# A change to a kernel

A Trainium2 kernel in Tile. Each change is traced through the code before it is run; then its result is given, and at the end why.

## The inputs

The reference program's inputs, by name, type and shape:

~~~text
r_user_embedding: float32 [1024, 128]
r_item_historical_embedding: float32 [1024, 100, 128]
r_item_embedding: float32 [1024, 128]
r_mask: int32 [1024, 100]
r_sequential_length: int32 [1024]
L0_rec_gru_Wih: float32 [384, 128]
L0_rec_gru_Whh: float32 [384, 128]
L0_rec_gru_bih: float32 [384]
L0_rec_gru_bhh: float32 [384]
L0_rec_att_W0: float32 [80, 512]
L0_rec_att_b0: float32 [80]
L0_rec_att_W1: float32 [40, 80]
L0_rec_att_b1: float32 [40]
L0_rec_att_W2: float32 [1, 40]
L0_rec_att_b2: float32 [1]
L0_rec_aug_Wr: float32 [128, 256]
L0_rec_aug_br: float32 [128]
L0_rec_aug_Wu: float32 [128, 256]
L0_rec_aug_bu: float32 [128]
L0_rec_aug_Wh: float32 [128, 256]
L0_rec_aug_bh: float32 [128]
L0_rec_ph_W0: float32 [200, 640]
L0_rec_ph_b0: float32 [200]
L0_rec_ph_W1: float32 [80, 200]
L0_rec_ph_b1: float32 [80]
L0_rec_ph_W2: float32 [1, 80]
L0_rec_ph_b2: float32 [1]
~~~

## The kernel

This version passes the check below. Parts that the changes do not touch are left out, as marked.

~~~python
from contextlib import ExitStack
import concourse.bass as bass
import concourse.tile as tile
from concourse import mybir
from concourse.bass import ts
from concourse.masks import make_identity
from concourse._compat import with_exitstack
F32 = mybir.dt.float32
BF16 = mybir.dt.bfloat16
I32 = mybir.dt.int32
U8 = mybir.dt.uint8
AF = mybir.ActivationFunctionType
ALU = mybir.AluOpType
AX = mybir.AxisListType
PSUM = bass.MemoryType.PSUM
DRAM = bass.MemoryType.DRAM
P = 128
B = 1024
T = 100
HB = 512
NH = B // HB
NG = B // P
GH = HB // P
R = 32
KH = HB // R
NK = B // R
A0, A1 = 80, 40
M0, M1 = 200, 80
MC = 100
QA, QB = (2, 3), (3, 2)
# ... lines 31 to 34 left out
SC = tuple(R * b + A1 - R for b in QB)
# ... lines 36 to 39 left out
ENDS = (*range(8, 81, 8), 86, 90, 93, 96, 98, T)
G = 4
WHOLE = 1
READ = [G] * WHOLE + [2 * G] * ((T - WHOLE * G) // (2 * G))
READ += [T - sum(READ)] * (sum(READ) < T)
FIRST = [sum(READ[:q]) for q in range(len(READ))]
AHEAD = 2
GATHER = 70
EIGHTH, LEAST = 8, R
ONE = 72
LINES = (((0, 2, 38), (16, 8, 41)), ((0, 40, 41),))
ROOM = [
# ... lines 52 to 54 left out
ALIVE = [[min(HB, 2 * -(-r // (2 * EIGHTH))) for r in room] for room in ROOM] + [[HB] * T]
WIDTHS = [[max(LEAST, n) for n in alive] for alive in ALIVE]
FREE_BANK, EARLY_BANKS, LATE_BANKS = 6, (2, 5, 6, 0), (3, 4, 1)
PR = P // NH
BQ = B // (P // R)
HALF_TIME = T // 2
@with_exitstack
def kernel_body(ctx: ExitStack, tc: tile.TileContext, a: dict, out: bass.AP):
    nc = tc.nc
    const = ctx.enter_context(tc.tile_pool(name="const", bufs=1))
    dram = ctx.enter_context(tc.tile_pool(name="dram", bufs=1, space=DRAM))
    keys_d = [
        dram.tile([B, n * P] if q < WHOLE else [NK * P, n * R], F32, name=f"keys_d{q}")
        for q, n in enumerate(READ)
    ]
    mask_d = dram.tile([T, B], BF16, name="mask_d")
    inv_d = dram.tile([B, 2], I32, name="inv_d")
    over_d = dram.tile([1, 1], I32, name="over_d")
    att_d = [dram.tile([T, HB], F32, name=f"att_d{i}") for i in range(NH)]
    pooled_d = [
        dram.tile([B, n], F32, name=f"pooled_d{j}") for j, n in enumerate((R, P - R))
    ]
    rlen_d = dram.tile([NG, P], F32, name="rlen_d")
    part_d = dram.tile([B, M0], F32, name="part_d")
    early_d = dram.tile([B, 1], F32, name="early_d")
    def load(name, shape, src=None, dt=F32):
        t = const.tile(shape, dt, name=name)
        nc.sync.dma_start(out=t, in_=a[name] if src is None else src)
        return t
    ident = const.tile([P, P], F32, name="ident")
    item = const.tile([P, B], F32, name="item")
    hist = const.tile([P, B], F32, name="hist")
    pooled = const.tile([P, NK, R], F32, name="pooled")
    idx = const.tile([P, GH, NH * 2], I32, name="idx")
    idx_k = const.tile([P, KH, NH], I32, name="idx_k")
    idx_p = const.tile([P, HB // PR], I32, name="idx_p")
    h_all = const.tile([P, NH, HB], F32, name="h_all")
    h3 = [h_all[:, i, :] for i in range(NH)]
    mid = ctx.enter_context(tc.tile_pool(name="mid", bufs=2))
    kx = ctx.enter_context(tc.tile_pool(name="kx", bufs=NH))
    later = {}
    def gather(dst, src, g, i):
        nc.gpsimd.indirect_dma_start(
            out=dst,
            out_offset=None,
            in_=src,
            in_offset=bass.IndirectOffsetOnAxis(ap=idx[:, g, 2 * i : 2 * i + 1], axis=0),
        )
    rows = {}
    def load_rows(q, i, width, tiles):
        n = READ[q]
        if q < WHOLE:
            r = rows[q, i] = tiles.tile([P, GH, n * P], F32, tag="once", name="rows")
# ... lines 108 to 112 left out
        some = [
            tiles.tile([P, KH // parts, n * R], F32, tag=tag, name="rows") for _ in range(parts)
        ]
        rows[q, i] = some
# ... lines 117 to 119 left out
    def load_row(q, i, k):
        some = rows[q, i]
        part, at = divmod(k, KH // len(some))
        r = some[part]
        if later.get("pace") is not None:
            nc.gpsimd.tensor_copy(r[:, at, 0:1], later["pace"])
        nc.gpsimd.indirect_dma_start(
            out=r[:, at, :],
            out_offset=None,
            in_=keys_d[q],
            in_offset=bass.IndirectOffsetOnAxis(ap=idx_k[:, k, i : i + 1], axis=0),
        )
    def all_of(steps):
        for _ in steps:
            pass
    def gru_phase(pools):
        wih = const.tile([P, 3, P], F32, name="wih")
        nc.sync.dma_start(out=wih, in_=a["wih"])
        xp = pools.enter_context(tc.tile_pool(name="xp", bufs=8))
        x_first = xp.tile([P, HB], F32, name="x")
# ... lines 140 to 142 left out
        x_second = xp.tile([P, HB], F32, name="x")
# ... lines 144 to 146 left out
        pre = pools.enter_context(tc.tile_pool(name="pre", bufs=1))
        brz = const.tile([P, 2], F32, name="brz")
        nc.gpsimd.memset(hist, 0.0)
        table = pre.tile([P, 1], F32, name="table")
        nc.scalar.activation(table, hist[:, 0:1], AF.Sigmoid)
        wk, wkq, wq, w12, bm = [], [], [], [], []
        for i in range(NH):
            for l, n in ((wk, "wk"), (wkq, "wkq"), (wq, "wq"), (w12, "w12_")):
                l.append(const.tile([P, P], F32, name=f"{n}{i}"))
                nc.gpsimd.memset(l[i], 0.0)
            bm.append(const.tile([P, 1], F32, name=f"bm{i}"))
            nc.gpsimd.memset(bm[i], 0.0)
        s_bs = []
        for j in range(2 * NH):
            s_bs.append(const.tile([P, HB], F32, name=f"s_b{j}"))
            nc.gpsimd.memset(s_bs[j], 0.0)
        q0 = pre.tile([P, B], F32, name="q0")
        hp = pools.enter_context(tc.tile_pool(name="hp", bufs=5))
        wp = pools.enter_context(tc.tile_pool(name="wp", bufs=2))
        sp = pools.enter_context(tc.tile_pool(name="sp", bufs=2))
        kp = pools.enter_context(tc.tile_pool(name="kp", bufs=3 * NH))
        ps = pools.enter_context(tc.tile_pool(name="ps", bufs=6, space=PSUM))
        pa = pools.enter_context(tc.tile_pool(name="pa", bufs=2, space=PSUM))
        idle = wp.tile([P, HB], F32, tag="kq", name="idle", bufs=2 * NH)
        nc.vector.memset(idle, 0.0)
        for _ in range(2):
            p = pa.tile([P, HB], F32, tag="a", name="pd")
# ... lines 174 to 193 left out
        def item_part():
            for i in range(NH):
                pq = ps.tile([P, HB], F32, tag="g", name="pq")
                nc.tensor.matmul(
                    pq, lhsT=wq[i], rhs=item[:, ts(i, HB)], start=True, stop=True
                )
                nc.scalar.activation(q0[:, ts(i, HB)], pq, AF.Identity, bias=bm[i])
        def load_later():
            once = dict(tag="once")
            mask_ti = mid.tile([T, B], I32, name="mask_ti", **once)
# ... lines 204 to 208 left out
            mask_tb = mid.tile([T, B], BF16, name="mask_tb", **once)
# ... lines 210 to 212 left out
            on = pre.tile([P, NK, T], U8, name="on")
            later["on"] = on
            for i in reversed(range(NH)):
                mask_i = mid.tile([P, KH, T], I32, name="mask_i", **once)
# ... lines 217 to 225 left out
            len_i = pre.tile([P, NG], I32, name="len_i")
            nc.sync.dma_start(out=len_i, in_=a["len_i"].rearrange("(g p) -> p g", p=P))
            step_i = pre.tile([P, T], I32, name="step_i")
            nc.gpsimd.iota(step_i, pattern=[[1, T]], base=0, channel_multiplier=0)
            ids = pre.tile([P, NG, 2], I32, name="ids")
            nc.gpsimd.iota(ids[:, :, 0], pattern=[[P, NG]], base=0, channel_multiplier=1)
            rooms = []
            for j, lines in enumerate(LINES):
                rooms.append(pre.tile([1, T], I32, name=f"room_i{j}"))
# ... lines 235 to 243 left out
            length = pre.tile([P, NG], F32, name="length")
            nc.scalar.copy(length, len_i)
            step = pre.tile([P, T], F32, name="step")
            nc.scalar.copy(step, step_i)
            own = pre.tile([P, NG], F32, name="own")
            nc.scalar.copy(own, ids[:, :, 0])
            room = []
            for j, room_i in enumerate(rooms):
                room.append(pre.tile([1, T], F32, name=f"room{j}"))
                nc.scalar.copy(room[-1], room_i)
            yield
            alive = mid.tile([P, NG, T], F32, name="alive", **once)
# ... lines 256 to 261 left out
            ones = pre.tile([P, 1], F32, name="ones")
            nc.gpsimd.memset(ones, 1.0)
            rlen = pre.tile([P, NG], F32, name="rlen")
            nc.vector.reciprocal(rlen, length)
            nc.sync.dma_start(out=rlen_d.rearrange("g p -> p g"), in_=rlen)
            len_r = mid.tile([P, B], I32, name="len_r", **once)
            nc.sync.dma_start(out=len_r, in_=a["len_i"].partition_broadcast(P))
            yield
            count = ps.tile([1, T], F32, tag="g", name="count")
# ... lines 271 to 274 left out
            over = pre.tile([1, len(LINES)], F32, name="over")
# ... lines 276 to 286 left out
            over_i = pre.tile([1, 1], I32, name="over_i")
# ... lines 288 to 290 left out
            order = mid.tile([P, B], F32, name="order", **once)
            nc.scalar.copy(order, len_r)
            yield
            row = mid.tile([P, B], F32, name="row", **once)
# ... lines 295 to 306 left out
            r3 = pre.tile([P, 1], F32, name="r3")
            quarter = pre.tile([P, 1], F32, name="quarter")
# ... lines 309 to 317 left out
            place = pre.tile([P, NG], F32, name="place")
# ... lines 319 to 326 left out
            rank = pre.tile([P, NG], F32, name="rank")
            rank_i = pre.tile([P, NG], I32, name="rank_i")
            for g in range(NG):
                above = mid.tile([P, B], F32, name="above", **once)
# ... lines 331 to 358 left out
            place_i = pre.tile([P, KH, NH, 2], I32, name="place_i")
            len_k = pre.tile([P, NK], I32, name="len_k")
# ... lines 361 to 371 left out
            last = pre.tile([P, NK], F32, name="last")
            nc.scalar.copy(last, len_k)
            column = pre.tile([P, R], F32, name="column")
            nc.vector.tensor_scalar(column, step[:, :R], quarter, None, ALU.add)
            yield
            used = pre.tile([P, NK, R], U8, name="used")
# ... lines 378 to 402 left out
        class Half:
            def __init__(self, i):
                self.i = i
                self.cols = ts(i, HB)
                self.ks = ts(i, KH)
                self.h = {}
                self.mv = self.copy = None
                self.first = {}
                self.todo = []
                self.x = {0: x_second if i else x_first}
                self.m = {}
                self.kt = {}
                self.s_bs = s_bs[i::NH]
            def load(self, t, again=False):
                if t or again:
                    x = xp.tile([P, HB], F32, name="x")
                    nc.sync.dma_start(out=x, in_=a["hist_x"][t][:, self.cols])
                    self.x[t] = x
            def load_mask(self, t):
                m = xp.tile([P, HB], BF16, name="m")
                nc.sync.dma_start(
                    out=m, in_=mask_d[t, self.cols].partition_broadcast(P)
                )
                self.m[t] = m
            def history(self, t):
                acc = hist[:, self.cols]
                x, m = self.x[t], self.m.pop(t)
                d = wp.tile([P, HB], F32, tag="kw", name="xm")
                nc.gpsimd.tensor_mul(d, x, m)
                nc.gpsimd.tensor_add(acc, acc, d)
            def gru(self, t, after_gate, after_sum):
                x = self.x[t]
                h = self.h[t - 1] if t else hist[:, self.cols]
                hn = hp.tile([P, HB], F32, tag="h", name="hn")
                self.h[t] = hn
                def gate(g, parts):
                    p = ps.tile([P, HB], F32, tag="g", name=f"ps{g}")
                    for j, (w, v) in enumerate(parts):
                        for q in range(P // R):
                            nc.tensor.matmul(
                                p[ts(q, R), :],
                                lhsT=w[:, g, ts(q, R)],
                                rhs=v,
                                start=(j == 0),
                                stop=(j == len(parts) - 1),
                            )
                    return p
                both = ((wih, x), (whh, h)) if t else ((wih, x),)
                pr = gate(0, both)
                r = wp.tile([P, HB], F32, tag="r", name="r")
                nc.scalar.activation(r, pr, AF.Sigmoid, bias=brz[:, 0:1])
# ... lines 454 to 456 left out
                pi = gate(2, ((wih, x),))
                pz = gate(1, both)
                u = wp.tile([P, HB], F32, tag="u", name="u")
                if t:
                    nc.vector.scalar_tensor_tensor(
# ... lines 462 to 464 left out
                        in1=r,
                        op0=ALU.add,
                        op1=ALU.mult,
                    )
# ... lines 469 to 474 left out
                d = wp.tile([P, HB], F32, tag="d", name="d")
                nc.vector.tensor_sub(d, h, pi)
                nc.vector.tensor_mul(d, pz, d)
                nc.vector.tensor_add(pi, pi, d)
                self.copy = hn, pi
                if t == T - 1 and self.i:
                    self.keep()
                kq = wp.tile([P, HB], F32, tag="kq", name="kq", bufs=2 * NH)
                nc.vector.tensor_mul(kq, pi, item[:, self.cols])
                self.first[t] = hn, kq
            def keep(self):
                if self.copy is not None:
                    nc.scalar.copy(*self.copy)
                    self.copy = None
            def transpose(self, t):
                q, n = divmod(t, G)
                h = self.h.pop(t) if t < T - 1 else self.h[t]
                if n == 0:
                    self.kt[q] = (kx if q % 4 == 1 else kp).tile(
                        [P, KH, G, R], F32, tag="kt", name="kt"
                    )
                kt = self.kt[q]
                nc.vector.transpose(kt[:, :, n, :], h.rearrange("p (k r) -> p k r", r=R))
                if q < WHOLE:
                    to = keys_d[q][self.cols, :].rearrange(
                        "(k r) (n a c) -> n a r k c", r=R, n=G, c=R
                    )
                    for p in range(P // R):
                        nc.sync.dma_start(
                            out=to[n, p], in_=kt[p * R : (p + 1) * R, :, n, :]
                        )
                elif n == G - 1 and t < T - 1:
                    self.store(q)
            def store(self, q):
                row, part = divmod(q - WHOLE, 2)
                nc.sync.dma_start(
                    out=keys_d[WHOLE + row].rearrange("(k p) m -> p k m", p=P)[
                        :, self.ks, ts(part, G * R)
                    ],
                    in_=self.kt[q].rearrange("p k n c -> p k (n c)"),
                )
            def pool(self, count, eng):
                while count and self.todo:
                    e, n, t = self.todo.pop(0)
                    count -= t is not None
                    acc = pooled[:, self.ks, :]
                    psum = eng is nc.vector and e[1] is not None
                    w = e[psum][:, self.ks, n].unsqueeze(2).to_broadcast(acc.shape)
                    if t is None:
                        eng.tensor_mul(acc, acc, w)
                        continue
                    k = self.kt[t // G][:, :, t % G, :]
                    if t == 0:
                        eng.tensor_mul(acc, k, w)
                    else:
                        if psum:
                            d = blocked(banks["kw"])
                        else:
                            d = wp.tile([P, KH, R], F32, tag="kw", name="kw")
                        eng.tensor_mul(d, k, w)
                        eng.tensor_add(acc, acc, d)
                    if t is not None and t % G == G - 1:
                        del self.kt[t // G]
            def load_features(self):
                self.rlen = xp.tile([P, HB], F32, tag="x", name="rlen")
                nc.sync.dma_start(
                    out=self.rlen,
                    in_=rlen_d.rearrange("g p -> (g p)")[self.cols].partition_broadcast(P),
                )
                self.user = xp.tile([P, HB], F32, tag="x", name="user")
                nc.sync.dma_start(out=self.user, in_=a["user"][:, self.cols])
            def cross_features(self):
                acc = hist[:, self.cols]
                nc.gpsimd.tensor_mul(acc, acc, self.rlen)
                self.cross = xp.tile([P, HB], F32, tag="x", name="cross")
                nc.gpsimd.tensor_mul(self.cross, item[:, self.cols], acc)
            def features(self, g):
                if g == 0:
                    self.part = kp.tile([P, GH, M0], F32, tag="kt", name="part")
                b = slice(self.i * HB + g * P, self.i * HB + (g + 1) * P)
                comb = (
                    self.user[:, ts(g, P)], item[:, b], hist[:, b], self.cross[:, ts(g, P)]
                )
                p = banks["f"][g % 2][:, :M0]
                for c, v in enumerate(comb):
                    nc.tensor.matmul(
# ... lines 561 to 566 left out
                yield
                nc.scalar.copy(self.part[:, g, :], p)
                if g == GH - 1:
                    nc.sync.dma_start(
                        out=part_d[self.cols, :].rearrange("(g p) f -> p g f", p=P),
                        in_=self.part,
                    )
                yield
        def blocked(t):
            return t.rearrange("p (k r) -> p k r", r=R)
        halves = [Half(i) for i in range(NH)]
        left = {}
        banks = {}
        def attend(t):
            p = left[t] = [pa.tile([P, HB], F32, tag="a", name="pm") for _ in halves]
            old = [half.mv if t else hist[:, half.cols] for half in halves]
            k_rows = slice(0 if t <= T else 2 * R, P)
            def pack(i, q, w, v, start, stop):
                s = ts(q, R)
                nc.tensor.matmul(p[i][s, :], lhsT=w[:, s], rhs=v, start=start, stop=stop)
            def first(i, q, j):
                if t < T:
                    w = (wk, wkq)[j][i]
                    pack(i, q, w, halves[i].first[t][j], j == 0 and q != QB[i], j == 1)
            def more(i, q):
                pack(i, q, w12[i][k_rows, :], old[i][k_rows, :], True, q == QA[i] or t >= T)
            for turn in range(2 * NH):
                i, j = divmod(turn, 2)
                for q in range(2):
                    first(i, q, j)
                if i == 0:
                    for q in range(2, P // R):
                        more((QA, QB)[j].index(q), q)
                else:
                    for q in range(2, P // R):
                        first(QB.index(q), q, j)
        blocks = [0, *ENDS]
        soft = {"stages": [], "exp": None, "j": 0}
        def take(t):
            if t < 0:
                return
            p = left.pop(t)
            rows = slice(0 if t < T else 2 * R, P)
            sums = []
            for half in halves:
                if t < T:
                    sums.append(wp.tile([P, HB], F32, name="f"))
                    nc.vector.tensor_add(sums[-1], p[half.i], q0[:, half.cols])
            for half in halves:
                half.mv = wp.tile([P, HB], F32, name="mv", bufs=4)
                to, of, bias = half.mv[rows, :], p[half.i][rows, :], bm[half.i][rows, :]
                if t < T:
                    nc.scalar.activation(to, sums[half.i], AF.Relu)
                else:
                    nc.scalar.activation(to, of, AF.Relu, bias=bias)
            s, j = t - 2, soft["j"]
            if s < 0:
                return
            for half in halves:
                nc.sync.dma_start(
                    out=s_bs[NH * (j % 2) + half.i].rearrange("(p r) f -> p r f", r=R)[
                        :, s - blocks[j], :
                    ],
                    in_=half.mv[SC[half.i] : SC[half.i] + 1, :]
                    .unsqueeze(1)
                    .to_broadcast([1, P // R, HB]),
                )
            if s == blocks[j + 1] - 1:
                softmax()
        def softmax():
            j = soft["j"]
            b0, b1 = blocks[j], blocks[j + 1]
            n, last = b1 - b0, b1 == T
            rows = n + (1 if j else 0)
            on = later["on"][:, :, b0:b1]
            top_old, den_old = soft.get("top"), soft.get("den")
            e = sp.tile([P, NK, 2 * G + 1], F32, name="e", bufs=3)
            both = e, None
            if banks:
                b = banks["e"].pop()
                both = e, b[:, : NK * (G + 1)].rearrange("p (k n) -> p k n", n=G + 1)
                e = both[1]
                top_n, den_n = (b[:, NK * m : NK * (m + 1)] for m in range(G + 1, G + 3))
            top = sp.tile([P, NK], F32, name="top", bufs=3)
            den = sp.tile([P, NK], F32, name="den", bufs=3)
            if both[1] is None:
                top_n, den_n = top, den
            soft.update(j=j + 1, top=top, den=den, e=both)
            def scores(i):
                ks = ts(i, KH)
                if banks:
                    pt = blocked(banks["pt"])
                else:
                    pt = pa.tile([P, KH, R], F32, tag="a", name="pt")
                nc.vector.transpose(
                    pt, s_bs[NH * (j % 2) + i].rearrange("p (k r) -> p k r", r=R)
                )
                nc.vector.tensor_mul(e[:, ks, :n], pt[:, :, :n], on[:, ks, :])
            def tops():
                scores(1)
                nc.vector.tensor_reduce(top_n, e[:, :, :n], AX.X, ALU.max)
                if j:
                    nc.vector.tensor_max(top, top_n, top_old)
                    nc.vector.tensor_sub(e[:, :, n], top_old, top_n)
                    if both[1] is not None:
                        nc.vector.tensor_scalar_min(e[:, :, n], e[:, :, n], 0.0)
                nc.vector.tensor_sub(
                    e[:, :, :n], e[:, :, :n], top.unsqueeze(2).to_broadcast([P, NK, n])
                )
                soft["exp"] = exponents
            def exponents():
                nc.scalar.activation(e[:, :, :rows], e[:, :, :rows], AF.Exp)
            def sums():
                nc.vector.tensor_mul(e[:, :, :n], e[:, :, :n], on)
                nc.vector.tensor_reduce(den_n, e[:, :, :n], AX.X, ALU.add)
                if j:
                    old = sp.tile([P, NK], F32, name="old")
                    nc.vector.tensor_mul(old, den_old, e[:, :, n])
                    nc.vector.tensor_add(den, den_n, old)
                if last:
                    nc.vector.reciprocal(den, den)
                    nc.vector.tensor_mul(
                        e[:, :, :rows],
                        e[:, :, :rows],
                        den.unsqueeze(2).to_broadcast([P, NK, rows]),
                    )
                if both[1] is not None:
                    nc.vector.tensor_copy(both[0][:, :, :rows], e[:, :, :rows])
                for half in halves:
                    if j:
                        half.todo.append((both, n, None))
                    half.todo += [(both, t - b0, t) for t in range(b0, b1)]
            soft["stages"] += [lambda: scores(0), tops, sums]
        def stage(count=1):
            for _ in range(count):
                if soft["stages"]:
                    soft["stages"].pop(0)()
        def exponents():
            if soft["exp"] is not None:
                soft["exp"]()
                soft["exp"] = None
        def nothing():
            pass
        rest = load_later()
        early = [load_rows(0, i, HB, mid) for i in range(NH)]
        more_early = load_rows(1, 0, HB, kx)
        def gather_early(n):
            for _ in range(n):
                next(more_early)
        late, again, early_from = 6, 24, 84
        for s in range(T):
# ... lines 718 to 721 left out
            def loads():
                for half in halves:
                    for m in range(1, AHEAD + 1) if s == 0 else (AHEAD,):
                        if s + m < T:
                            half.load(s + m)
                            if s + m >= late:
                                half.load_mask(s + m)
                    if s == T - AHEAD:
                        half.load_features()
                if more_history and due == 0:
                    halves[i].load(n, again=True)
                    halves[i].load_mask(n)
            def after_gate():
                halves[1].keep()
                if s:
                    take(s - 2)
                loads()
            staged = None
            for half in halves:
                half.gru(
                    s,
                    after_gate if half.i == 0 else halves[0].keep,
                    (lambda: half.transpose(s - 1)) if s else nothing,
                )
                if half.i == 0:
                    staged = bool(soft["stages"])
                    stage(0 if last else 1)
            exponents()
            if s == 0:
                attention_weights()
# ... lines 752 to 757 left out
            for n_x in range(s + (s > early_from), min(s + (s >= early_from), T - 1) + 1):
                for half in halves:
                    if n_x >= late:
                        half.history(n_x)
            for half in halves:
                if last:
                    half.cross_features()
            if s == T - 2:
                gather_early(4)
            for half in halves:
                half.pool(2 if len(half.todo) > 7 or s >= 92 else 1, nc.gpsimd)
                if s >= GATHER:
                    next(early[half.i], None)
            if more_history and due == 2:
                halves[i].history(n)
        all_of(rest)
        b = [ps.tile([P, HB], F32, tag="g", name="last") for _ in range(6)]
        banks.update(e=[b[0], b[5]], kw=b[4], pt=b[3], f=[b[1], b[2]])
        features = [half.features(g) for half in halves for g in range(GH)]
        def some(*these):
            for f in these:
                next(features[f])
        gather_early(4)
        some(0, 1)
        take(T - 2)
        attend(T - 1)
        stage(2)
        weights = soft["e"][0]
        exponents()
        some(0, 1)
        some(2, 3)
        take(T - 1)
        some(2, 3)
        attend(T)
        some(4)
        for half in halves:
            half.transpose(T - 1)
        stage()
        n = ENDS[-3] - ENDS[-4] + 1
        copy = banks["e"][0][:, : NK * n].rearrange("p (k n) -> p k n", n=n)
        nc.vector.tensor_copy(copy, weights[:, :, :n])
        for half in halves:
            half.todo = [
                ((w[0], copy if w[0] is weights else None), n, t) for w, n, t in half.todo
            ]
        halves[0].pool(T, nc.gpsimd)
        halves[1].pool(1, nc.vector)
        stage()
        take(T)
        some(4)
        attend(T + 1)
        some(5, 6)
        stage()
        take(T + 1)
        exponents()
        some(5, 6)
        some(7)
        for half in halves:
            half.store((T - 1) // G)
        halves[1].pool(T, nc.vector)
        stage()
        gather_early(3)
        halves[0].pool(T, nc.gpsimd)
        some(7)
        stage(2)
        exponents()
        stage()
        halves[0].pool(T, nc.gpsimd)
        halves[1].pool(T, nc.vector)
        gather_early(3)
        for half in reversed(halves):
            t = blocked(s_bs[NH * (soft["j"] % 2) + half.i])
            nc.vector.tensor_mul(t, later["used"][:, half.ks, :], pooled[:, half.ks, :])
            first, others = (
                d[half.cols, :].rearrange("(k r) (p c) -> p r k c", r=R, c=R) for d in pooled_d
            )
            nc.sync.dma_start(out=first[0], in_=t[:R])
            later["att", half.i] = [
                (others[p - 1], t[p * R : (p + 1) * R]) for p in range(1, P // R)
            ]
        for to, t in later["att", 1]:
            nc.sync.dma_start(out=to, in_=t)
    def augru_phase(pools, widths, alive):
        qp = pools.enter_context(tc.tile_pool(name="qp3", bufs=4 * NH))
        fp = pools.enter_context(tc.tile_pool(name="fp3", bufs=NH))
        wp = pools.enter_context(tc.tile_pool(name="wp3", bufs=3))
        sp = pools.enter_context(tc.tile_pool(name="sp3", bufs=2))
        kp = pools.enter_context(tc.tile_pool(name="kp3", bufs=4))
        minus = [wp.tile([P, P], F32, name=f"minus{j}", bufs=1) for j in range(2)]
        one = min((t for t in range(T) if widths[t] <= ONE), default=T)
        sums = {}
        ps = [
            pools.enter_context(tc.tile_pool(name=f"ps3_{n}", bufs=1, space=PSUM))
            for n in range(7)
        ]
        pa = pools.enter_context(tc.tile_pool(name="pa3", bufs=1, space=PSUM))
        wr, wu, wh = later["wr"], later["wu"], later["wh"]
        keys, att, opened, resets, states = {}, {}, {}, {}, {}
        later["pace"] = None
        ring = [*LATE_BANKS, *EARLY_BANKS]
        def bank(name, n=None):
            if n is None:
                n = ring.pop(0)
                ring.append(n)
            return ps[n].tile([P, HB], F32, tag="g", name=name)
        def first_step(i):
            k = keys.pop((0, i))
            gates = []
            for j, (n, f) in enumerate((("u", AF.Sigmoid), ("h", AF.Tanh))):
                if j:
                    p = pa.tile([P, HB], F32, tag="a", name=f"p{n}")
                else:
                    p = bank(f"p{n}", FREE_BANK)
                nc.tensor.matmul(p, lhsT=later["w" + n][:, 1, :], rhs=k, start=True, stop=True)
                gate = fp.tile([P, HB], F32, name=f"first_{n}")
                nc.scalar.activation(gate, p, f, bias=later["b" + n])
                gates.append(gate)
            return gates
        def gather_weights(i):
            r = wp.tile([P, GH, P], F32, tag="att_r", name="att_r", bufs=2)
            for g in range(GH):
                gather(r[:, g, :R], pooled_d[0], g, i)
            return r
        def gather_more():
            for i in range(NH):
                for g in range(GH):
                    r = sorted_rows[i][:, g, R:]
                    nc.gpsimd.tensor_copy(r[:, 0:1], later["pace"])
                    gather(r, pooled_d[1], g, i)
                    yield
        def weight_row(t, i, p):
            for g in range(GH):
                nc.tensor.matmul(
                    p[:, ts(g, P)],
                    lhsT=sorted_rows[i][:, g, t : t + 1].to_broadcast([P, P]),
                    rhs=ident,
                    start=True,
                    stop=True,
                )
        def first_state(i, p):
            weight_row(0, i, p)
            u, h = gates[i]
            nc.vector.tensor_mul(p, p, u)
            nc.vector.tensor_mul(h3[i], p, h)
        def first_weights(i, p):
            weight_row(1, i, p)
            at = att[1, i] = wp.tile([P, HB], F32, name="at", bufs=6)
            nc.scalar.copy(at, p)
        def store_weights(i, p, t0=0, t1=R):
            n = t1 - t0
            for g in range(GH):
                nc.tensor.transpose(p[:n, ts(g, P)], sorted_rows[i][:, g, t0:t1], ident)
            rows_t = wp.tile([P, HB], F32, tag="att_t", name="att_t", bufs=2)
            nc.vector.tensor_copy(rows_t[:n, :], p[:n, :])
            nc.sync.dma_start(out=att_d[i][t0:t1], in_=rows_t[:n, :])
            if t0 == 0:
                load_att(2, i)
        def load_att(t, i):
            w = widths[t]
            if t >= one and i:
                at = att.pop((t, 0))
            else:
                at = wp.tile([P, HB], F32, name="at", bufs=6)
            att[t, i] = at
            if t >= one:
                at = at[:, ts(i, P)]
            nc.sync.dma_start(
                out=at[:, :w], in_=att_d[i][t, :w].partition_broadcast(P)
            )
        def load_key(t, i, n=None):
            q = max(j for j, first in enumerate(FIRST) if first <= t)
            w, m, r = widths[t], t - FIRST[q], rows[q, i]
            if t >= one and i:
                k = keys.pop((t, 0))
            else:
                k = qp.tile([P, HB], F32, name="k3")
            keys[t, i] = k
            if t >= one:
                k = k[:, ts(i, P)]
            if q < WHOLE:
                p = pa.tile([P, HB], F32, tag="a", name="pk3") if n is None else bank("pk3", n)
                for g in range(-(-w // P)):
                    nc.tensor.transpose(p[:, ts(g, P)], r[:, g, ts(m, P)], ident)
                nc.scalar.copy(k[:, :w], p[:, :w])
            else:
                w, n = -(-w // R), KH // len(r)
                for j, part in enumerate(r):
                    u = min(w - j * n, n)
                    if u > 0:
                        nc.vector.transpose(
                            k.rearrange("p (k r) -> p k r", r=R)[:, j * n : j * n + u, :],
                            part[:, :u, ts(m, R)],
                        )
        def open_gates(t, i, banks=(None,) * 3):
            k = keys.pop((t, i))[:, : widths[t]]
            for m, name, n in zip((wr, wh, wu), ("pr", "ph", "pu"), banks):
                p = opened[t, i, name] = bank(name, n)[:, : widths[t]]
                nc.tensor.matmul(p, lhsT=m[:, 1, :], rhs=k, start=True, stop=False)
        def close_gate(t, i, name, m, v):
            p = opened.pop((t, i, name))
            nc.tensor.matmul(p, lhsT=m[:, 0, :], rhs=v, start=False, stop=True)
            return p
        def open_state(t, i):
            r, u, rest = resets.pop((t, i))
            ph = close_gate(t, i, "ph", wh, r)
            c = wp.tile([P, HB], F32, name="c3")[:, : widths[t]]
            nc.scalar.activation(c, ph, AF.Tanh, bias=later["bh"])
            states[i] = u, c, rest, h3[i][:, : widths[t]]
        def half_step(t, i):
            w, h = widths[t], h3[i][:, : widths[t]]
            before, after = ((t - 1, 1), (t, 1)) if i == 0 else ((t, 0), (t + 1, 0))
            if before in resets:
                open_state(*before)
            pr = close_gate(t, i, "pr", wr, h)
            pu = close_gate(t, i, "pu", wu, h)
            nc.scalar.activation(pr, pr, AF.Sigmoid, bias=later["br"])
            nc.scalar.activation(pu, pu, AF.Sigmoid, bias=later["bu"])
            state = states.pop(1 - i, None)
            if state is not None:
                nc.vector.tensor_mul(state[0], state[0], state[1])
            r = wp.tile([P, HB], F32, name="r3")[:, :w]
            nc.vector.tensor_mul(r, h, pr)
            if state is not None:
                nc.vector.tensor_sub(state[3], state[0], state[2])
            if t == 1 and i == 0:
                store_weights(0, pa.tile([P, HB], F32, tag="a", name="pw"))
                first_state(1, spare)
            elif t == 1:
                first_weights(1, spare)
            nc.vector.tensor_mul(pu, pu, att.pop((t, i))[:, :w])
            rest = wp.tile([P, HB], F32, name="rest")[:, :w]
            nc.vector.scalar_tensor_tensor(
                out=rest, in0=pu, scalar=1.0, in1=h, op0=ALU.subtract, op1=ALU.mult
            )
            later["pace"] = rest[:, 0:1]
            resets[t, i] = r, pu, rest
            if after[0] < min(T, one) and (*after, "pr") not in opened:
                open_gates(*after)
            elif after[0] == one < T:
                open_both(one, "pr", "pu", "ph")
            if t == 1 and i:
                store_weights(1, spare)
            if t + 2 < T:
                load_att(t + 2, i)
            if t == FIRST[1] - 1:
                load_key(t + 1, i)
            if FIRST[1] - 2 < t < T - 2:
                load_key(t + 2, i)
        def both(tile, w, step=None):
            step = step or w
            return tile[:, : NH * step].rearrange("p (i w) -> p i w", i=NH)[:, :, :w]
        def open_both(t, *names):
            w = widths[t]
            for name in names:
                p = opened[t, name] = bank(name)
                m = {"pr": wr, "ph": wh, "pu": wu}[name]
                nc.tensor.matmul(
                    both(p, w), lhsT=m[:, 1, :], rhs=both(keys[t, 1], w, P),
                    start=True, stop=False,
                )
        def add_both(t, name, m, v, stop):
            w = widths[t]
            nc.tensor.matmul(
                both(opened[t, name], w), lhsT=m, rhs=v[:, :, :w], start=False, stop=stop
            )
        def whole_step(t):
            w = widths[t]
            h = h_all[:, :, :w]
            last = sums.pop(t - 1, None)
            if last is None:
                add_both(t, "pr", wr[:, 0, :], h, True)
                add_both(t, "pu", wu[:, 0, :], h, True)
            else:
                c, rest, old = last
                add_both(t, "pr", wr[:, 0, :], c, True)
                add_both(t, "pu", wu[:, 0, :], c, True)
                nc.vector.tensor_sub(old, c, rest)
            pr, pu = (both(opened.pop((t, name)), w) for name in ("pr", "pu"))
            nc.scalar.activation(pr, pr, AF.Sigmoid, bias=later["br"])
            nc.scalar.activation(pu, pu, AF.Sigmoid, bias=later["bu"])
            if t + 1 < T:
                open_both(t + 1, "pr", "pu")
            if t + 2 < T:
                load_key(t + 2, 0)
            tile = wp.tile([P, HB], F32, name="r3")
            r = both(tile, w)
            nc.vector.tensor_mul(r, h, pr)
            nc.vector.tensor_mul(pu, pu, both(att.pop((t, 1)), w, P))
            later["pace"] = tile[:, 0:1]
            rest = both(wp.tile([P, HB], F32, name="rest"), w)
            nc.vector.scalar_tensor_tensor(
                out=rest, in0=pu, scalar=1.0, in1=h, op0=ALU.subtract, op1=ALU.mult
            )
            add_both(t, "ph", wh[:, 0, :], r, True)
            c = both(wp.tile([P, HB], F32, name="c3"), w)
            nc.scalar.activation(
                c, both(opened.pop((t, "ph")), w), AF.Tanh, bias=later["bh"]
            )
            if t + 1 < T:
                open_both(t + 1, "ph")
                add_both(t + 1, "pr", minus[0], rest, False)
                add_both(t + 1, "pu", minus[1], rest, False)
            if t + 2 < T:
                load_key(t + 2, 1)
                for i in range(NH):
                    load_att(t + 2, i)
            nc.vector.tensor_mul(c, pu, c)
            sums[t] = c, rest, h
        def last_state(i):
            u, c, rest, h = states.pop(i)
            nc.vector.tensor_mul(u, u, c)
            nc.vector.tensor_sub(h, u, rest)
        def predict(g, last=False):
# ... lines 1071 to 1073 left out
            def of_pool(name):
                return bank(name) if last else pa.tile([P, HB], F32, tag="a", name=name)
            def rows_of(out_ap, in_ap, o, i):
                nc.gpsimd.indirect_dma_start(
                    out=out_ap,
                    out_offset=o and bass.IndirectOffsetOnAxis(ap=idx_p[:, g : g + 1], axis=0),
                    in_=in_ap,
                    in_offset=i and bass.IndirectOffsetOnAxis(ap=idx_p[:, g : g + 1], axis=0),
                )
            part = sp.tile([P, M0], F32, tag=f"part_{tag}", name="part3")
            rows_of(part, part_d, None, True)
            yield
            f0 = sp.tile([MC, n, P], F32, name="f0")
            p0 = [of_pool("p0") for _ in range(n if last else 1)]
            p0 = [p0[j if last else 0][:MC, ts(0 if last else j, P)] for j in range(n)]
            def of_part(j):
                nc.tensor.matmul(
                    p0[j], lhsT=part[:, ts(j, MC)], rhs=ident, start=True, stop=False
                )
            def of_state(j, i):
                nc.tensor.matmul(
                    p0[j][:, ts(i, PR)],
                    lhsT=m0[:, 4, ts(j, MC)],
                    rhs=h3[i][:, ts(g, PR)],
                    start=False,
                    stop=i == NH - 1,
                )
            if last and one < T:
                for j in range(n):
                    of_part(j)
                yield
                for j in range(n):
                    nc.tensor.matmul(
                        p0[j].rearrange("p (i r) -> p i r", i=NH),
                        lhsT=m0[:, 4, ts(j, MC)],
                        rhs=h_all[:, :, ts(g, PR)],
                        start=False,
                        stop=True,
                    )
# ... lines 1113 to 1137 left out
            f1 = sp.tile([M1, P], F32, name="f1")
# ... lines 1139 to 1143 left out
            y = sp.tile([P, 1], F32, name="y")
# ... lines 1145 to 1163 left out
        def last_places():
            own = sp.tile([P, 1], F32, name="own3", bufs=1)
            nc.gpsimd.tensor_copy(own, idx_p[:, 0:1])
            later["places"] = []
            for i in range(NH):
                row = wp.tile([P, HB], F32, tag="att_r", name="places", bufs=2)
                nc.gpsimd.iota(
                    row,
                    pattern=[[1, HB]],
# ... lines 1173 to 1175 left out
                )
                nc.gpsimd.tensor_scalar(row, row, own, None, ALU.is_equal)
                later["places"].append(row)
        def earlier_results():
            later["all_y"] = wp.tile([P, BQ], F32, tag="att_t", name="all_y", bufs=2)
            nc.sync.dma_start(
                out=later["all_y"],
                in_=early_d.rearrange("(q c) o -> q (o c)", c=BQ)
                .unsqueeze(1)
                .to_broadcast([P // R, R, BQ]),
            )
        def gathers(q):
            for i in range(NH):
                yield from load_rows(q, i, widths[FIRST[q]], kp)
        def spread(q):
            ahead = 3 if widths[FIRST[q]] > HB // 2 else 4
            n = NH * -(-widths[FIRST[q]] // R)
            return spread_over(n, NH * (FIRST[q] - FIRST[q - 1] + 1 - ahead))
        def spread_over(n, slots):
            done = [-(-j * n // slots) for j in range(slots + 1)]
            return [b - a for a, b in zip(done, done[1:])]
        for i in range(NH):
            load_key(0, i, (None, FREE_BANK)[i])
        gates = [first_step(i) for i in range(NH)]
        for i in range(NH):
            load_key(1, i, (FREE_BANK, None)[i])
        for to, t in later["att", 0]:
            nc.scalar.dma_start(out=to, in_=t)
        sorted_rows = [gather_weights(i) for i in range(NH)]
        for k in range(14, KH):
            load_row(1, 0, k)
        for i in range(NH):
            load_key(2, i, (FREE_BANK, None)[i])
        open_gates(1, 1, EARLY_BANKS)
        open_gates(1, 0, LATE_BANKS)
        for i in range(NH):
            load_key(3, i)
        spare = bank("spare", EARLY_BANKS[-1])
        first_state(0, pa.tile([P, HB], F32, tag="a", name="first"))
        first_weights(0, spare)
        ahead = load_rows(1, 1, widths[FIRST[1]], kp)
        due = spread_over(-(-widths[FIRST[1]] // R), NH * (FIRST[1] - 2))
        more = gather_more()
        jobs, final = [], None
        for t in range(1, T):
            if t == one:
                open_state(t - 1, 1)
                last_state(1)
            if t + 1 in FIRST[1:-1]:
                all_of(ahead)
                ahead, due = gathers(FIRST.index(t + 1) + 1), spread(FIRST.index(t + 1) + 1)
            for i in range(NH):
                if t < one:
                    half_step(t, i)
                elif i == 0:
                    whole_step(t)
                for _ in range(due.pop(0) if due else 0):
                    next(ahead, None)
                if t > FIRST[1]:
                    next(more, None)
                if t == FIRST[2]:
                    store_weights(i, pa.tile([P, HB], F32, tag="a", name="pw"), R, T)
                for n, job in enumerate(list(jobs)):
                    job[0] += 1
                    if n == 0 and job[0] > 2 * G and next(job[1], job) is job:
                        jobs.remove(job)
            left = alive[t + 1] if t + 1 < T else 0
            for g in range(1, HB // PR):
# ... lines 1244 to 1250 left out
            if t == HALF_TIME:
                last_places()
                for m, to in zip((wr, wu), minus):
                    nc.gpsimd.tensor_scalar_mul(to, m[:, 0, :], -1.0)
        for _, job in jobs:
            all_of(job)
# ... lines 1257 to 1268 left out
    def augru(n):
        with ExitStack() as pools, tc.manual_schedule():
            augru_phase(pools, WIDTHS[n], ALIVE[n])
# ... lines 1272 to 1279 left out
def _laid_out(np, r):
    def blocks(w, k):
        return w.reshape(w.shape[0], k, -1).transpose(2, 1, 0)
    def gates(w):
        return w.reshape(3, P, P).transpose(2, 0, 1)
    w = {k[len("L0_rec_") :]: v for k, v in r.items() if k.startswith("L0_rec_")}
    d = {
        "hist_x": r["r_item_historical_embedding"].transpose(1, 2, 0),
        "user": r["r_user_embedding"].T,
        "item": r["r_item_embedding"].T,
        "mask": r["r_mask"],
        "mask_ti": r["r_mask"].T,
# ... lines 1292 to 1316 left out
def kernel(**inputs):
# ... lines 1318 to 1321 left out
    from concourse.bass_utils import run_bass_kernel_spmd as _run
    nc = _bacc.Bacc("TRN2", target_bir_lowering=False, num_devices=1)
    arrays, args = {}, {}
    laid = _laid_out(_np, {k: _np.asarray(v) for k, v in inputs.items()})
    for name, v in laid.items():
        arrays[f"in_{name}"] = v
        args[name] = nc.dram_tensor(
            f"in_{name}", v.shape, _mybir.dt.from_np(v.dtype), kind="ExternalInput"
        ).ap()
    out = nc.dram_tensor("out_0", (B,), F32, kind="ExternalOutput").ap()
# ... lines 1332 to 1336 left out
~~~

## The check

Each version is built for the chip and then run in the instruction-level simulator with its race detector on. The run must end, and the outputs must be finite and agree with the reference within bounds. A version can fail by a data race, a semaphore race, a deadlock, NaN or inf, wrong values, a read of memory that it has not written, or a refusal by the build. The simulator fills memory that was never written with NaN and refuses most reads of bytes that still belong to an earlier tile. Tile gives a tile its slot at its first write; tiles of one tag take their slots in the order in which the code first writes them, while other ready work may be reordered; a deadlock over slots is found when the kernel is built. The race detector takes semaphore waits and drains, with what follows from them, as order. Queue order serves between TensorE's matmuls and transposes, except in the row-tile case below; on another engine it does not order a compute instruction's write after an earlier compute instruction's read, whatever the distance. It also counts as data races, when nothing orders them, two engines on one PSUM bank and 32-partition quadrant, reads included; two matmuls from different row tiles of one tiling mode into one bank and quadrant; and two Pool instructions in which different Q7 cores both read or both write the same 16 partitions, the cores being counted from each operand's start partition. A wait on an engine's compute instruction covers its earlier compute instructions. Most reads of SBUF or PSUM bytes last written under another tensor's name are refused, padding included.

## Change 1, to the kernel above

~~~diff
--- before.py
+++ after.py
@@ -588,7 +588,15 @@
                 if t < T:
                     w = (wk, wkq)[j][i]
                     pack(i, q, w, halves[i].first[t][j], j == 0 and q != QB[i], j == 1)
+            def query(i, *groups):
+                for q in groups:
+                    pack(i, q, wq[i], item[:, halves[i].cols], False, False)
             def more(i, q):
+                if j and T - 2 <= t < T:
+                    query(i, 0, 1)
+                    if i:
+                        query(1, QB[1])
+                        query(0, QB[0])
                 pack(i, q, w12[i][k_rows, :], old[i][k_rows, :], True, q == QA[i] or t >= T)
             for turn in range(2 * NH):
                 i, j = divmod(turn, 2)
@@ -609,13 +617,13 @@
             rows = slice(0 if t < T else 2 * R, P)
             sums = []
             for half in halves:
-                if t < T:
+                if t < T - 2:
                     sums.append(wp.tile([P, HB], F32, name="f"))
                     nc.vector.tensor_add(sums[-1], p[half.i], q0[:, half.cols])
             for half in halves:
                 half.mv = wp.tile([P, HB], F32, name="mv", bufs=4)
                 to, of, bias = half.mv[rows, :], p[half.i][rows, :], bm[half.i][rows, :]
-                if t < T:
+                if t < T - 2:
                     nc.scalar.activation(to, sums[half.i], AF.Relu)
                 else:
                     nc.scalar.activation(to, of, AF.Relu, bias=bias)
@@ -678,10 +686,17 @@
                 nc.scalar.activation(e[:, :, :rows], e[:, :, :rows], AF.Exp)
             def sums():
                 nc.vector.tensor_mul(e[:, :, :n], e[:, :, :n], on)
-                nc.vector.tensor_reduce(den_n, e[:, :, :n], AX.X, ALU.add)
+                f, old = e, None
+                if banks and both[1] is None:
+                    b = banks["e"][0]
+                    f = soft["copy"] = b[:, : NK * rows].rearrange("p (k n) -> p k n", n=rows)
+                    old = b[:, HB - NK :]
+                    nc.vector.tensor_copy(f, e[:, :, :rows])
+                nc.vector.tensor_reduce(den_n, f[:, :, :n], AX.X, ALU.add)
                 if j:
-                    old = sp.tile([P, NK], F32, name="old")
-                    nc.vector.tensor_mul(old, den_old, e[:, :, n])
+                    if old is None:
+                        old = sp.tile([P, NK], F32, name="old")
+                    nc.vector.tensor_mul(old, den_old, f[:, :, n])
                     nc.vector.tensor_add(den, den_n, old)
                 if last:
                     nc.vector.reciprocal(den, den)
@@ -785,17 +800,15 @@
         weights = soft["e"][0]
         exponents()
         some(0, 1)
-        some(2, 3)
+        some(2)
         take(T - 1)
-        some(2, 3)
+        some(2)
         attend(T)
-        some(4)
+        some(3)
         for half in halves:
             half.transpose(T - 1)
         stage()
-        n = ENDS[-3] - ENDS[-4] + 1
-        copy = banks["e"][0][:, : NK * n].rearrange("p (k n) -> p k n", n=n)
-        nc.vector.tensor_copy(copy, weights[:, :, :n])
+        copy = soft["copy"]
         for half in halves:
             half.todo = [
                 ((w[0], copy if w[0] is weights else None), n, t) for w, n, t in half.todo
@@ -804,21 +817,22 @@
         halves[1].pool(1, nc.vector)
         stage()
         take(T)
-        some(4)
+        some(3)
         attend(T + 1)
-        some(5, 6)
+        some(4, 5)
         stage()
+        exponents()
         take(T + 1)
-        exponents()
-        some(5, 6)
-        some(7)
+        some(4, 5)
+        some(6, 7)
+        halves[1].pool(1, nc.vector)
+        stage()
+        halves[0].pool(T, nc.gpsimd)
+        gather_early(2)
+        halves[1].pool(2, nc.vector)
+        some(6, 7)
         for half in halves:
             half.store((T - 1) // G)
-        halves[1].pool(T, nc.vector)
-        stage()
-        gather_early(3)
-        halves[0].pool(T, nc.gpsimd)
-        some(7)
         stage(2)
         exponents()
         stage()
@@ -835,8 +849,6 @@
             later["att", half.i] = [
                 (others[p - 1], t[p * R : (p + 1) * R]) for p in range(1, P // R)
             ]
-        for to, t in later["att", 1]:
-            nc.sync.dma_start(out=to, in_=t)
     def augru_phase(pools, widths, alive):
         qp = pools.enter_context(tc.tile_pool(name="qp3", bufs=4 * NH))
         fp = pools.enter_context(tc.tile_pool(name="fp3", bufs=NH))
@@ -1199,10 +1211,8 @@
         gates = [first_step(i) for i in range(NH)]
         for i in range(NH):
             load_key(1, i, (FREE_BANK, None)[i])
-        for to, t in later["att", 0]:
-            nc.scalar.dma_start(out=to, in_=t)
         sorted_rows = [gather_weights(i) for i in range(NH)]
-        for k in range(14, KH):
+        for k in range(13, KH):
             load_row(1, 0, k)
         for i in range(NH):
             load_key(2, i, (FREE_BANK, None)[i])
@@ -1225,6 +1235,9 @@
                 all_of(ahead)
                 ahead, due = gathers(FIRST.index(t + 1) + 1), spread(FIRST.index(t + 1) + 1)
             for i in range(NH):
+                if t == FIRST[1] - 2:
+                    for to, of in later["att", i]:
+                        nc.sync.dma_start(out=to, in_=of)
                 if t < one:
                     half_step(t, i)
                 elif i == 0:
~~~

### Trace

**Step 1. The hunks.**
- `attend`: new `query` packs `wq[i]` × `item` into `p[i]` quadrants with `start=False`. It is called from `more` when `j and T - 2 <= t < T`.
- `take`: for t = 98 and 99 the add of `q0` goes away, and Relu reads PSUM with `bias=bm`.
- `sums`: one block's exponents are copied to `banks["e"][0]`, and `old` takes columns 480–511 there.
- Tail: `some`, `pool`, `exponents` and `gather_early` are reordered; `copy = soft["copy"]`.
- The `later["att", i]` stores move to sync at `t == FIRST[1] - 2`.
- `load_row(1, 0, k)` starts at 13.

**Step 2. Which values `query` sees.** Inside `more(i, q)`, `i` is the parameter and `j` is the enclosing variable of `attend`, set by `i, j = divmod(turn, 2)`. `more` runs only in the branch `if i == 0`, so in turns 0 and 1. With QA = (2, 3) and QB = (3, 2):
- Turn 0 (j = 0): `first(0,0,0)`, `first(0,1,0)`, `more(0,2)`, `more(1,3)`. No query, since j is 0.
- Turn 1 (j = 1): `first(0,0,1)`, `first(0,1,1)`, `more(1,2)`, `more(0,3)`.
- Turn 2: `first(1,0,0)`, `first(1,1,0)`, `first(1,2,0)`, `first(0,3,0)`.
- Turn 3: the same four with j = 1.

**Step 3. Trip t = 98, matmul by matmul.** `more(1,2)` issues `query(1, 0, 1)`, then `query(1, QB[1])` into half 1 quadrant 2, then `query(0, QB[0])` into half 0 quadrant 3. Only then comes its own `pack(i, q, w12..., True, ...)`, half 1 quadrant 2. `more(0,3)` issues `query(0, 0, 1)`, then `pack` with `start=True` on half 0 quadrant 3.

**Step 4. Do the query sums survive?** The Trainium skill's PSUM page says a `first_mm` matmul clears the written bits of the bank in the quadrants it writes and overwrites its outputs. By destination:
- Half 0, quadrants 0 and 1: `first(0,q,0)` started them in turn 0 and the query follows, so it is added. This survives.
- Half 0, quadrant 3: the query, then `more(0,3)` with `start=True`. The query's product is overwritten.
- Half 1, quadrant 2: the query, then `more(1,2)` with `start=True`. Overwritten.
- Half 1, quadrants 0 and 1: the query in turn 1, then `first(1,q,0)` in turn 2. Its start is `j == 0 and q != QB[i]`, with QB[1] = 2, so it is True for q = 0 and 1. Overwritten.

All four overwrites cover the full 512 columns of the same 32 rows, and program order on the same bytes is kept, so no schedule rescues them.

**Step 5. Is the lost term supplied elsewhere?** Formerly `take` added `q0`, which `item_part` makes as `wq` × `item` plus `bm`. Now `if t < T - 2` skips that add for t = 98 and 99, and `bias=bias` restores only `bm`. So half 1 loses its whole query term in its first-layer rows, and half 0 loses the part in quadrant 3. With A0 = 80, quadrants 0 and 1 hold 64 of the first-layer rows, and the remaining 16 belong to the QB quadrant. How `attention_weights` fills `wq` is left out, but dropping `q0` from all rows of half 1 cannot be neutral unless `wq` is zero, and `q0` would then have no purpose. Scores s = 98 and 99 pass through `mv` of those steps, so users with mask 1 there get changed attention weights, which feed `pooled` and through it the recurrent steps. The values stay finite through Relu and Exp unless the magnitudes are extreme.

**Step 6. Does the early query read foreign bytes?** `query(1, 0, 1)` is the first write of this `pm` tile in those rows, with `start=False`. Earlier `pm` matmuls left bits set in the `pa` bank, so the accumulation adds onto an earlier tile's sums. If the simulator counts an accumulate as a read, it would refuse here, before the values are compared. The printed rules speak of reads by name and of written-bits, and do not settle that for a matmul output. The wrong sum of step 4 does not depend on it.

**Step 7. Operands of `sums`.** For block 93–95, `softmax` ran in `take(97)` before `banks` was set, so `both[1]` is None, rows = 4, and the copy takes columns 0–127, clear of 480–511. The VectorE ops have one PSUM input each: `den_old` is SBUF beside `f[:, :, n]`, and `den_n` is SBUF beside `old`. Legal. `soft["copy"]` is set by the `stage()` just before it is read.

**Step 8. Is `copy` overwritten early?** `softmax` of `take(99)` pops b[5], that of `take(101)` pops b[0]. The first write of the last block into b[0] is in `stage(2)`. Running `pool` by hand, block 90–92 is drained in the loop: its `sums` come at s = 98, two entries there, one at s = 99. Half 1 then takes None and 93, then 94, then 95 with the next None and 96 in `pool(2)`. All uses of `copy` precede `stage(2)`. Closed.

**Step 9. `store` after `halves[0].pool(T)`.** `kt[24]` is deleted only at t = 99, whose entries appear in the final `sums`. It still exists at `store`.

**Step 10. Gathers and moved stores.** `gather_early` totals 4 + 4 + 2 + 3 = 13, matching `range(13, KH)`. The stores come at t = 2, while `gather_more` advances only for `t > FIRST[1]`, that is t > 4, and Tile tracks `pooled_d[1]`. The feature banks alternate: 2 finishes before 3 starts, and 4, 5 before 6, 7.

**Step 11. Weighing.** The certain fault is the query product placed before the starting matmuls, lost for half 1 and for quadrant 3 of half 0 at t = 98 and 99. A refusal at the accumulation onto old bytes is possible and would come sooner. The forecast is finite but wrong outputs.

Verdict before the run: it gives wrong values (chance of passing: 5 in 100).

### Result

The version read memory that it had not written, or went out of bounds.

~~~text
RuntimeError: Attempt to read data for psum tensor pm_14328 (id: 1027) accessed memory that's potentially conflicting with
  - pm_14174 (line 581, id: 1017)
~~~

## Why change 1 failed

Another version passed the same check. Against the failing version:

~~~diff
--- before.py
+++ after.py
@@ -588,18 +588,18 @@
                 if t < T:
                     w = (wk, wkq)[j][i]
                     pack(i, q, w, halves[i].first[t][j], j == 0 and q != QB[i], j == 1)
+            def more(i, q):
+                pack(i, q, w12[i][k_rows, :], old[i][k_rows, :], True, q == QA[i] or t >= T)
             def query(i, *groups):
                 for q in groups:
                     pack(i, q, wq[i], item[:, halves[i].cols], False, False)
-            def more(i, q):
+            for turn in range(2 * NH):
+                i, j = divmod(turn, 2)
                 if j and T - 2 <= t < T:
                     query(i, 0, 1)
                     if i:
                         query(1, QB[1])
                         query(0, QB[0])
-                pack(i, q, w12[i][k_rows, :], old[i][k_rows, :], True, q == QA[i] or t >= T)
-            for turn in range(2 * NH):
-                i, j = divmod(turn, 2)
                 for q in range(2):
                     first(i, q, j)
                 if i == 0:
@@ -1235,15 +1235,15 @@
                 all_of(ahead)
                 ahead, due = gathers(FIRST.index(t + 1) + 1), spread(FIRST.index(t + 1) + 1)
             for i in range(NH):
-                if t == FIRST[1] - 2:
-                    for to, of in later["att", i]:
-                        nc.sync.dma_start(out=to, in_=of)
                 if t < one:
                     half_step(t, i)
                 elif i == 0:
                     whole_step(t)
                 for _ in range(due.pop(0) if due else 0):
                     next(ahead, None)
+                if t == FIRST[1] - 2:
+                    for to, of in later["att", i]:
+                        nc.sync.dma_start(out=to, in_=of)
                 if t > FIRST[1]:
                     next(more, None)
                 if t == FIRST[2]:
~~~

In `attend`, `more` sits inside turn 1 with `j` = 1. At t = 98 its first call, `more(1, 2)`, issues `query(1, 0, 1)` before anything has started half 1's quadrants 0 and 1. Their starting matmuls are `first(1, 0, 0)` and `first(1, 1, 0)` in turn 2. `query` packs with `False, False`, so neither matmul clears the written-bits.

The Trainium skill's PSUM page decides the case: a matmul without `first_mm` adds wherever the bit is set, so it reads the old word. The bank comes from `pa` (`bufs=2`, tag "a"), and earlier `pm` matmuls left bits set there. The old sum belongs to another `pm` tile, and the check refuses such a read. The message names two `pm` tensors but no instruction, so `query(1, 0, 1)` at t = 98 is the likely reader.

The repair calls `query` from the turn loop. In turn 1 half 0's quadrants 0 and 1 were started in turn 0. By turn 3 half 1's quadrants 0 and 1 were started in turn 2, and half 1's quadrant 2 and half 0's quadrant 3 by `more` in turn 1. That cures the order.

A chip would be harmed as well, by that page's rules: the later `start=True` matmuls overwrite the stale sums together with the query products, so the term is lost for half 1 and for quadrant 3 of half 0 (not run).

The trace in hindsight. Step 6 went wrong, and step 11 ranked by it. Step 6 found the very access, `query(1, 0, 1)` as "the first write of this `pm` tile in those rows, with `start=False`", then said the rules "do not settle that for a matmul output". They do: the PSUM page says such a matmul adds onto the existing word where the bit is set, which is a read, and the check says "Most reads of SBUF or PSUM bytes last written under another tensor's name are refused". `pa.tile([P, HB], F32, tag="a", name="pm")` made afresh for each `attend` gives the other name. The refusal was therefore certain and came during the run, ahead of any comparison of outputs; step 11 put the wrong sums first.

Step 6 also missed that half 1's quadrant 2 and half 0's quadrant 3 have the same unstarted first write. Steps 3 and 4 hold: the lost query term is a real second fault, and the passing version does not have it, because its queries follow the starting matmuls.

To carry over. In this form: when a `start=False` matmul is added to a PSUM group, list for each bank and quadrant the first matmul issued into the new tile: if it does not start the group, it reads the previous tile's sums wherever their bits are set, and a later `start=True` matmul on the same rows and columns discards what it added.
